# A change to a kernel

A Trainium2 kernel in raw Bass. Each change is traced through the code before it is run; then its result is given, and at the end why.

## The inputs

The reference program's inputs, by name, type and shape:

~~~text
x: float32 [6250, 128]
src: int32 [206250]
dst: int32 [206250]
edge_attr_48: float32 [206250, 48]
L0_gnn_w_self: float32 [128, 128]
L0_gnn_w_neigh: float32 [128, 128]
L0_gnn_b_neigh: float32 [128]
L1_gnn_Wl: float32 [128, 128]
L1_gnn_bl: float32 [128]
L1_gnn_Wr: float32 [128, 128]
L1_gnn_gn_weight: float32 [128]
L1_gnn_gn_bias: float32 [128]
L1_gnn_mean_scale: float32 [128]
L2_gnn_W: float32 [3, 128, 128]
L2_gnn_att_src: float32 [3, 4, 32]
L2_gnn_att_dst: float32 [3, 4, 32]
L2_gnn_bias: float32 [3, 128]
L3_gnn_u: float32 [64, 16]
L3_gnn_W1: float32 [288, 256]
L3_gnn_b1: float32 [256]
L3_gnn_W2: float32 [256, 128]
L3_gnn_b2: float32 [128]
~~~

## The kernel

This version passes the check below. Parts that the changes do not touch are left out, as marked.

~~~python
from collections import namedtuple
from contextlib import ExitStack
import concourse.bass as bass
from concourse import mybir
P = 128
D = 128
HEADS = 4
HC = D // HEADS
# ... lines 9 to 14 stand in the diff
HID = 256
ROUND = 8
GROUP = 32
TG = 7
# ... lines 19 to 21 left out
PARTS = 3
LEAD = 8
BATCH = 4
# ... lines 25 to 29 left out
UNIT = 16 // SUB
RING = 4 * UNIT
CELL_GROUP = 128 // SUB
PAIR = 2
BUFS = 4
PW = 3 * D + 2
EDGE_START = -4.0e37
FAR = -1.0e30
# ... lines 38 to 56 left out
def build_graph_network(nc, g, a, out):
    NT, NS, NB, NR, NG = g.tiles, g.slots, g.blocks, g.rows, g.groups
    NTG = NT // TG
    KB = g.cell_blocks
# ... lines 61 to 64 left out
    BW = CELLS * CELL_GROUP
    FREE = 1
# ... lines 67 to 69 left out
    table = nc.dram_tensor("row_table", [NT * P, ROW], F32).ap()
    edge_cells = nc.dram_tensor("edge_cells", [NR, 2 * P], F32).ap()
# ... lines 72 to 78 stand in the diff
    with ExitStack() as ctx:
        def sb(name, shape, dt=F32):
            return ctx.enter_context(nc.sbuf_tensor(name, shape, dt))
        def sem(name):
            return ctx.enter_context(nc.semaphore(name))
        def sems(stage, names):
# ... lines 85 to 91 stand in the diff
        taken = [0]
        def carve(size):
            taken[0] += size
# ... lines 95 to 97 left out
        H = carve(NT * ROW).rearrange("p (t w) -> p t w", w=ROW)
        acc = sb("acc", [P, NT * ROW])
# ... lines 100 to 110 left out
        degree, inv_degree, has_edge, no_edge_far, real_node, rows_before = (
            node_stat[:, k, :] for k in range(6))
        last_row = sb("last_row", [P, NT], I32)
        ident = sb("ident", [P, P])
        col256 = sb("col256", [P, 2 * P])
        col_index = col256[:, 0:P]
# ... lines 117 to 122 left out
        ones = sb("ones", [P, P])
        part_index = sb("part_index", [P, 1])
        w_self = sb("w_self", [D, D])
# ... lines 126 to 138 stand in the diff
        WEIGHTS = 2 * LAYERS * HEADS + 18 + LAYERS
        GW = TG * D
        scratch_mem = carve(SCRATCH)
        def over(start, parts, *shape):
            size = 1
            for n in shape:
                size *= n
            v = scratch_mem[0:parts, start:start + size]
            return v.rearrange("p (a b) -> p a b", a=shape[0]) if len(shape) == 2 else v
# ... lines 148 to 153 stand in the diff
        ln_coef = sb("ln_coef", [P, 2, TG])
        rest = sb("rest", [P, TG, HEADS])
# ... lines 156 to 208 left out
        CELL_HOMES, first = [], 0
# ... lines 210 to 221 left out
        taken[0] = 0
        Hp = carve(NT * PW // 2 + NT * PW % 2).bitcast(BF16)[:, 0:NT * PW].rearrange("p (t w) -> p t w", w=PW)
        cell_mem = [carve(BW // 2).bitcast(BF16) for _ in range(BUFS)]
        hot_src = carve(RING * P // 2).bitcast(BF16).rearrange("p (r e t) -> p r e t", e=P, t=PAIR)
        hot_cell = carve(RING * CELLS // 2).bitcast(BF16).rearrange("p (r e t) -> p r e t", e=CELLS, t=PAIR)
# ... lines 227 to 234 stand in the diff
        x_last_flat = big[:, 0:NT * D]
        EARLY = GROUP * ROW // D
# ... lines 237 to 247 left out
        merge = sb("merge", [P, 3, 2, NB])
# ... lines 249 to 260 left out
        parts_t = dst_parts[:, :].rearrange("p (t m h) -> p t m h", m=PARTS, h=HEADS)
        score_t = dst_score[:, :].rearrange("p (t h) -> p t h", h=HEADS)
        def flat(b):
            return bank[:, b:b + 2, :].rearrange("p a b -> p (a b)")[:, 0:TG * P]
        def cols(b, t):
# ... lines 266 to 277 stand in the diff
        tick = sem("pool_tick")
        pe_tick = sem("tensor_tick")
        dve_tick = sem("vector_tick")
        act_tick = sem("scalar_tick")
# ... lines 282 to 290 stand in the diff
                           "carry_spread bound_loaded joined x_back")
        att = sems("att", "staged picked rows_loaded turned dst_scored summed added flags0 flags1 "
                          "scored score_rows firsts ends crossed cross_rows maxima max_back shifted prob "
                          "log_scale scale_rows scale weighted used")
        att_gathered = [[sem(f"att{n}_gathered{b}") for b in range(2)] for n in range(LAYERS)]
# ... lines 296 to 314 left out
        QG = GROUP // 4
# ... lines 316 to 321 stand in the diff
                    step(it, f)
        def stored_cells(f):
            return CB + (1 if f < LEFT else 0)
        def over_groups(eng, steps):
            def run(i):
                for step, by in steps:
                    if not isinstance(i, int) or 0 <= i + by < NTG:
                        step(i + by)
            ahead = max(by for _, by in steps)
            for i in range(-ahead, 0):
                run(i)
            if NTG > ahead:
                with eng.Fori(0, NTG - ahead) as i:
                    run(i)
            for i in range(max(NTG - ahead, 0), NTG):
                run(i)
        @block.sync
        def _(sp):
# ... lines 340 to 357 left out
            for dst, src in ((w_self[:, :], a["w_self"]), (w_neigh[:, :], a["w_neigh"]),
# ... lines 359 to 361 left out
                             (w1[0:2 * EA, 1, :], a["w1"][D:D + 2 * EA, :]),
# ... lines 363 to 369 stand in the diff
                             (b1[:, :], a["b1"].rearrange("(m k) -> k m", k=P)),
                             (norm_par[:, 0, :], a["gn_weight"].unsqueeze(0).to_broadcast([P, D])),
                             (norm_par[:, 1, :], a["gn_bias"].unsqueeze(0).to_broadcast([P, D])),
                             (norm_par[:, 2, :], a["mean_scale"].unsqueeze(0).to_broadcast([P, D]))):
# ... lines 374 to 380 stand in the diff
            def store_rows(i):
                sp.dma_start(table.rearrange("(t p) w -> p t w", p=P)[:, bass.ds(i * TG, TG), :],
                             H[:, bass.ds(i * TG, TG), :]).then_inc(table_stored, 16)
# ... lines 384 to 403 left out
            def scan_loads(n, group, q):
# ... lines 405 to 407 left out
                for half in range(2):
                    sp.dma_start(ea_flag[half * EA:(half + 1) * EA, q, :, :],
                                 segment_flags[:, bass.ds(half * EH + r * SCAN, SCAN)].unsqueeze(0)
                                 .to_broadcast([EA, 2, SCAN])).then_inc(st_loaded[q], 16)
            sp.dma_start(bound[:, :], a["dst_line"][EH:EH + 2].unsqueeze(0).to_broadcast([P, 2])
                         ).then_inc(st.bound_loaded, 16)
            sp.wait_ge(d0.joined, CG + 3)
            for f in range(BUFS):
# ... lines 416 to 424 stand in the diff
                sp.dma_start(cell_mem[f], cells_of(it * BUFS + f + BUFS)).then_inc(cells_moved[f], 16)
# ... lines 426 to 437 stand in the diff
                             ).then_inc(att.rows_loaded, 16)
            def load_flags(slot, b):
                for view, col in ((start_flag, 0), (end_flag, 1)):
                    sp.dma_start(view[:, b, :].rearrange("s (h e) -> s h e", h=HEADS),
# ... lines 442 to 448 stand in the diff
            sp.wait_ge(st.x_kept, 16)
            sp.wait_ge(pre.flags_stored, 32)
            for n in range(LAYERS):
# ... lines 452 to 471 left out
                        scan_loads(n, NG - 1, q)
# ... lines 473 to 479 stand in the diff
            sp.dma_start(X_LAST[:, 0:EARLY, :], x_kept[:, 0:EARLY, :]).then_inc(st.x_back, 16)
            sp.wait_ge(att.summed, (LAYERS * NG + 2) * NBATCH)
            sp.dma_start(X_LAST[:, EARLY:NT, :], x_kept[:, EARLY:NT, :]).then_inc(st.x_back, 16)
            with sp.Fori(0, NTG) as i:
                sp.wait_ge(n3.added, i + 1 + FREE)
# ... lines 485 to 488 left out
        def _(pool):
# ... lines 490 to 516 left out
            pool.wait_ge(n1.inverted, 1)
            pool.wait_ge(pre.x_again, 16)
            pool.sem_inc(n1.turned, FREE)
            with pool.Fori(0, NTG) as i:
                scale_sums(n1, i)
# ... lines 522 to 527 stand in the diff
                scale_sums(n2, i)
                x_group = X[:, bass.ds(i * TG, TG), :]
                for m in range(PARTS):
                    pool.tensor_tensor(x_group, x_group, Hp[:, bass.ds(i * TG, TG), m * D:(m + 1) * D], ALU.add)
                    pool.drain()
# ... lines 533 to 565 left out
        def _(act):
            def root(i, base):
                act.wait_ge(ln.var, base + i + 1)
                nc.scalar.activation(ln_root[:, 1, :], ln_root[:, 0, :], ACT.Sqrt).then_inc(ln.root, 1)
            def normalise(i, base, out, rows=x_flat):
                act.wait_ge(ln.coef, base + i + 1)
                act.sem_inc(act_tick, 1)
                for t in range(TG):
                    done = nc.scalar.activation(out(t), rows[:, bass.ds(i * (TG * D) + t * D, D)], ACT.Relu,
                                                scale=ln_coef[:, 0, t:t + 1], bias=ln_coef[:, 1, t:t + 1])
                done.then_inc(ln.normed, 1)
            def to_xn(t):
                return xn_flat[:, t * D:(t + 1) * D]
            def scan_place(n, group, q):
                r = n * (NG * 2) + group * 2 + q
                act.wait_ge(st_loaded[q], 48 * (n * NG + 1) + group * 48)
                act.wait_ge(st.copied, r * 2 + 2 * FREE)
                act.sem_inc(act_tick, 1)
# ... lines 584 to 607 stand in the diff
            for batch in range(-(-2 * KB // 16)):
                first, last = 16 * batch, min(16 * (batch + 1), 2 * KB)
# ... lines 610 to 630 left out
            def scan_copy(n, group, q, m):
# ... lines 632 to 635 left out
                nc.scalar.copy(ea_out[:, q, :, :, (1 - m) * EA:(2 - m) * EA],
                               bank[:, 0, 0:SCAN_CHUNKS * 2 * EA].rearrange("p (c s f) -> p s c f",
                                                                           s=2, f=EA)).then_inc(st.copied, 1)
                if m == 1:
                    act.wait_ge(st.copied, r * 2 + 2 + 2 * FREE)
                    act.sem_inc(act_tick, 1)
                    for half in range(2):
# ... lines 643 to 655 stand in the diff
                nc.scalar.activation(acc_t[:, bass.ds(i * TG, TG), 0:D], by_tile(flat(4)), ACT.Gelu
                                     ).then_inc(n2.gelu, 1)
# ... lines 658 to 779 left out
        def _(pe):
# ... lines 781 to 871 left out
            for k in range(2):
                pe.wait_ge(d0.folded, CG + 2 + k)
                pe.wait_ge(d0.added, CG + 2 + k)
                combine(D + 1).then_inc(d0.joined, 1)
# ... lines 876 to 882 stand in the diff
                                       .rearrange("p o d -> p (o d)"), ident_bf[:, :],
                                       start=m == 0, stop=m == PARTS - 1)
                mm.then_inc(s.turned, 1)
                pe.wait_ge(s.scaled, i + 1)
                for t in range(TG):
# ... lines 888 to 913 stand in the diff
                pe.wait_ge(d1.folded, it * BUFS + f + 1)
                second_stage(f, f % 2, range(NT // 2), 3 * D)
                pe.wait_ge(d1.folded, it * BUFS + f + 2)
                pe.wait_ge(d1.added, it * BUFS + f + 1)
                combine(D).then_inc(d1.joined, 1)
                second_stage(f, f % 2, range(NT // 2, NT), 3 * D).then_inc(d1.summed, 1)
# ... lines 920 to 922 left out
# ... lines 923 to 933 stand in the diff
                    mm = pe.matmul(bank[:, 6 + k, 0:D], ones[:, :], sums[:, t, :], start=t == 0, stop=t == TG - 1)
                mm.then_inc(n2.colsum, 1)
            def table_turn(ready, base, k, i):
                pe.wait_ge(ready, base + i + 1)
                if not (isinstance(i, int) and i == 0):
                    pe.wait_ge(tab.copied, k * NTG + i)
                    pe.sem_inc(pe_tick, 1)
                for t in range(TG):
                    mm = pe.transpose(cols(0, t), xn[:, t, :], ident[:, :])
# ... lines 943 to 962 stand in the diff
            for n in range(LAYERS):
                def score_quarter(j, slot):
                    _, at = nc.values_load_multi_w_load_instructions(
# ... lines 966 to 1035 left out
                def pe_group(it, b, head, ahead):
# ... lines 1037 to 1060 left out
                    if ahead:
# ... lines 1062 to 1067 stand in the diff
                turn_crossings(n * NG)
# ... lines 1069 to 1111 left out
        def _(dve):
            def then():
                dve.drain()
# ... lines 1115 to 1225 left out
            def norm_coef(i, base):
                dve.wait_ge(ln.normed, base + i + FREE)
                dve.wait_ge(ln.root, base + i + 1)
                dve.reciprocal(ln_coef[:, 0, :], ln_root[:, 1, :])
                then()
                dve.scalar_tensor_tensor(out=ln_coef[:, 1, :], in0=ln_mean_var[:, :, 0], scalar=-1.0,
                                         in1=ln_coef[:, 0, :], op0=ALU.mult, op1=ALU.mult).then_inc(ln.coef, 1)
# ... lines 1233 to 1253 left out
            for first, n, rows in CELL_HOMES:
                done = dve.tensor_tensor(rows[:, :, 0:P], rows[:, :, 0:P],
                                         tmp[:, first:first + n].unsqueeze(2).to_broadcast([P, n, P]), ALU.subtract)
            done.then_inc(pre.keyed, 1)
            part_rows(NTG - 1, 0)
# ... lines 1259 to 1265 stand in the diff
            dve.wait_ge(pre.rows_gathered, 16 * NB)
# ... lines 1267 to 1376 left out
            def join_streams():
# ... lines 1378 to 1382 left out
                with dve.Fori(0, NTG) as i:
# ... lines 1384 to 1394 left out
                    dve.tensor_tensor(rows[:, :, EA:2 * EA], rows[:, :, EA:2 * EA], bound_part, ALU.max
# ... lines 1396 to 1406 stand in the diff
                x_group = X[:, bass.ds(i * TG, TG), :]
                dve.tensor_tensor(x_group, x_group, by_tile(flat(4)), ALU.add).then_inc(n1.taken, 1)
# ... lines 1409 to 1412 left out
            with dve.Fori(0, NTG - 1) as i:
                join_first(i + 1)
# ... lines 1415 to 1428 stand in the diff
            then()
            dve.tensor_copy(last_row[:, :], rows_before)
# ... lines 1431 to 1435 left out
            dve.tensor_scalar(on_bound[:, 0, :], real_node, bound_f[:, 0:1], bound_f[:, 2:3], ALU.is_equal, ALU.mult)
# ... lines 1437 to 1466 stand in the diff
                put_sum(group + 2, (d1.joined, group + 1), (d1.added, group + 1), D)
                fold(group + 2, f % 2, (d1.summed, group + 1), D).then_inc(d1.folded, 1)
# ... lines 1469 to 1472 left out
            dve.wait_ge(d1.added, CG + 2)
            def mask_padding():
                for t in range(g.nodes // P, NT):
                    done = dve.tensor_scalar(acc_t[:, t, 0:D], acc_t[:, t, 0:D], real_node[:, t:t + 1], None, ALU.mult)
# ... lines 1477 to 1485 stand in the diff
                return dve.tensor_tensor(xc[:, :, :], xc[:, :, :], acc_t[:, bass.ds(i * TG, TG), 0:D], ALU.add)
            def sum_f_before_last(i):
                if not (isinstance(i, int) and i == NTG - 1):
# ... lines 1489 to 1495 stand in the diff
            sum_f(NTG - 1).then_inc(n2.gathered_sums, 1)
            dve.wait_ge(n2.colsum, 1)
# ... lines 1498 to 1519 left out
            for i in range(max(NTG - 2, 0), NTG):
                then()
                sums = sum_squares(i)
                sums.then_inc(n2.summed if i < NTG - 1 else n2.gathered_sums, 1)
            dve.wait_ge(n2.colsum, 2)
            dve.tensor_scalar(tr_b[:, 1, :], bank[:, 7, 0:D], 1.0 / g.nodes, EPS, ALU.mult, ALU.add
                              ).then_inc(n2.colvar, 1)
            dve.wait_ge(n2.colroot, 1)
            dve.reciprocal(tr_b[:, 1, :], tr_b[:, 3, :])
            then()
# ... lines 1530 to 1558 stand in the diff
            dve.memset(log_scale[:, :], 0.0)
# ... lines 1560 to 1566 left out
            for n in range(LAYERS):
# ... lines 1568 to 1722 left out
                def weigh_sums(i):
                    sums = heads(acc_t[:, bass.ds(i * TG, TG), :])[:, :, :, 0:HC]
                    dve.tensor_tensor(sums, sums, att_w[:, 4, bass.ds(i * TG, TG), :].unsqueeze(3)
                                      .to_broadcast([P, TG, HEADS, HC]), ALU.mult)
                    own = xc[:, :, :].rearrange("p t (h c) -> p t h c", h=HEADS)
                    dve.tensor_tensor(own, heads(H[:, bass.ds(i * TG, TG), :])[:, :, :, 0:HC],
# ... lines 1729 to 1737 stand in the diff
# ... lines 1738 to 1742 left out
                if n < LAYERS - 1:
                    def elu_next(i):
# ... lines 1745 to 1751 stand in the diff
                elu(i, xc[:, :, :]).then_inc(n3.elu, 1)
# ... lines 1753 to 1824 left out
~~~

## The check

Each version is built for the chip and then run in the instruction-level simulator with its race detector on. The run must end, and the outputs must be finite and agree with the reference within bounds. A version can fail by a data race, a semaphore race, a deadlock, NaN or inf, wrong values, a read of memory that it has not written, or a refusal by the build. The simulator fills memory that was never written with NaN and refuses most reads of bytes that still belong to an earlier tile. The race detector takes semaphore waits and drains, with what follows from them, as order. Queue order serves between TensorE's matmuls and transposes, except in the row-tile case below; on another engine it does not order a compute instruction's write after an earlier compute instruction's read, whatever the distance. It also counts as data races, when nothing orders them, two engines on one PSUM bank and 32-partition quadrant, reads included; two matmuls from different row tiles of one tiling mode into one bank and quadrant; and two Pool instructions in which different Q7 cores both read or both write the same 16 partitions, the cores being counted from each operand's start partition. A wait on an engine's compute instruction covers its earlier compute instructions. Most reads of SBUF or PSUM bytes last written under another tensor's name are refused, padding included.

## Change 1, to the kernel above

~~~diff
--- before.py
+++ after.py
@@ -9,6 +9,7 @@
 HW = HC + 1
 AW = HEADS * HW
 ROW = AW + HEADS
+TW = ROW + HEADS
 LAYERS = 3
 EA = 48
 UD = 16
@@ -72,7 +73,8 @@
     cell_rows = nc.dram_tensor("cell_rows", [CG, P, BW], BF16).ap()
     change_rows = nc.dram_tensor("change_rows", [NR, P + 1], F32).ap()
     dst_rows = nc.dram_tensor("dst_rows", [NR + GROUP, P], BF16).ap()
-    slot_masks = nc.dram_tensor("slot_masks", [3, NR + GROUP], F32).ap()
+    MASK_ROWS = NB + 1
+    slot_masks = nc.dram_tensor("slot_masks", [3, MASK_ROWS * P + 1], F32).ap()
     segment_flags = nc.dram_tensor("segment_flags", [2, NR * P], BF16).ap()
     x_saved = nc.dram_tensor("x_saved", [NT * P, D], F32).ap()
     edge_stats = nc.dram_tensor("edge_stats", [NR * P, 2 * EA], F32).ap()
@@ -85,7 +87,7 @@
             return namedtuple(stage, names)(*[sem(f"{stage}_{n}") for n in names.split()])
         ctx.enter_context(nc.allow_non_contiguous_dma(reason="tables of indices, a few KB"))
         bank = ctx.enter_context(nc.psum_tensor("bank", [P, 8, 512], F32))
-        SCRATCH = 6 * TG * D + 3 * TG * EA
+        SCRATCH = 6 * TG * D + max(3 * TG * EA, TG * D)
         DENSE = NT * PW // 2 + 1 + BUFS * BW // 2 + RING * (P + CELLS) // 2 + 2 * P + D + 2
         ARENA = max(NT * ROW + 2 * GROUP * ROW + GROUP * P + SCRATCH, DENSE)
         arena = sb("arena", [P, ARENA])
@@ -126,13 +128,17 @@
         w_neigh = sb("w_neigh", [D, D])
         w_l = sb("w_l", [D, D])
         w_r = sb("w_r", [D, D])
-        w_att = sb("w_att", [D, LAYERS, D + 2 * HEADS])
+        w_att = sb("w_att", [D, LAYERS, D])
         att_vec = sb("att_vec", [D, LAYERS, 2 * HEADS])
         w1 = sb("w1", [P, 4, HID])
         w2 = sb("w2", [P, 2, D])
-        bias_row = sb("bias_row", [1, D])
+        bias_row = sb("bias_row", [PARTS, D])
+        bias_parts = sb("bias_parts", [PARTS, D], BF16)
+        part_ones = sb("part_ones", [PARTS, P], BF16)
         node_bias = sb("node_bias", [P, 2, D])
-        att_bias = sb("att_bias", [P, LAYERS, D])
+        att_bias = sb("att_bias", [PARTS, LAYERS, D])
+        w_tab = sb("w_tab", [D, LAYERS, TW])
+        tab_bias = sb("tab_bias", [PARTS, LAYERS, TW], BF16)
         norm_par = sb("norm_par", [P, 3, D])
         u0 = sb("u0", [UD, 1])
         b1 = sb("b1", [P, 2])
@@ -148,6 +154,14 @@
         xc, sq, xn, tr_a, tr_b = (over(n * GW, P, TG, D) for n in range(5))
         tr_c = over(5 * GW, EA, TG, P)
         cat = over(6 * GW, P, TG, 3 * EA)
+        tr_d, tr_e = (over(n * GW, P, TG, D) for n in (5, 6))
+        att_part = scratch_mem[0:PARTS, 0:PARTS * LAYERS * D // 2].bitcast(BF16).rearrange(
+            "p (m n d) -> p m n d", m=PARTS, n=LAYERS)
+        att_own = over(2 * GW, PARTS, LAYERS, D)
+        bias_own = over(2 * GW + LAYERS * D, PARTS, D)
+        bias_part = scratch_mem[0:PARTS, PARTS * LAYERS * D // 2:PARTS * (LAYERS + 1) * D // 2].bitcast(BF16).rearrange(
+            "p (m d) -> p m d", m=PARTS)
+        turned_own, turned_mean = (tr_a, tr_d), (tr_b, tr_e)
         ln_stats = sb("ln_stats", [P, TG, 6])
         ln_mean_var = sb("ln_mean_var", [P, TG, 2])
         ln_root = sb("ln_root", [P, 2, TG])
@@ -227,8 +241,11 @@
         place = carve(2 * P)
         folded = carve(D + 2)
         assert taken[0] <= ARENA
-        masks_row = scratch_mem[0:1, 0:3 * (NR + GROUP)].rearrange("p (m n) -> p m n", m=3)
-        line_a, line_b, line_c, line_d = (acc[0:1, n * NR:(n + 1) * NR] for n in range(4))
+        mask_rows = cell_mem[0][0:3 * MASK_ROWS, 0:2 * P].bitcast(F32)
+        one_down, one_over = (place[:, n * P:(n + 1) * P] for n in range(2))
+        ends_before = bank[:, 7, P:P + 2 * NB].rearrange("p (m k) -> p m k", m=2)
+        mask_cols = sb("mask_cols", [P, 3, MASK_ROWS])
+        prev_ends = sb("prev_ends", [P, 2, NB])
         end_cols = sb("end_cols", [P, 2, NB])
         att_w = big[:, NT * D:NT * (D + 6 * HEADS)].rearrange("p (m t h) -> p m t h", m=6, h=HEADS)
         X_LAST = big[:, 0:NT * D].rearrange("p (t d) -> p t d", d=D)
@@ -266,12 +283,21 @@
             return bank[:, b + t // 4, (t % 4) * P:(t % 4 + 1) * P]
         def by_tile(v):
             return v.rearrange("p (t d) -> p t d", t=TG)
+        def table_cols(i, t):
+            b = 2 + 3 * (i % 2)
+            return bank[:, b + t // 3, t % 3 * TW:(t % 3 + 1) * TW]
+        def table_banks(i):
+            b = 2 + 3 * (i % 2)
+            return (((0, 6), bank[:, b:b + 2, 0:3 * TW].rearrange("p b (t w) -> p b t w", w=TW)),
+                    ((6, TG), bank[:, b + 2:b + 3, 0:TW].rearrange("p b (t w) -> p b t w", w=TW)))
+        def by_bank(v, size):
+            return v.rearrange("p (b t) w -> p b t w", b=2 if size == 6 else 1)
         rows_a = bank[:, 0:4, :].rearrange("p a b -> p (a b)")
         rows_b = bank[:, 4:8, :].rearrange("p a b -> p (a b)")
         pre = sems("pre", "x_loaded weights_loaded tables_loaded zeroed iota merged kept prefixed spread cells_made "
                           "cells_stored dst_kept dst_stored indexed cells_gathered rows_gathered keyed turned_c copied_c "
                           "split turned copied_a copied_b edge_flags flags_stored changes changes_stored "
-                          "w_made w_kept ends_turned masks_ready masks_stored "
+                          "w_made w_kept shifts_made masks_ready masks_turned masks_kept masks_stored "
                           "x_again")
         d0 = sems("d0", "begun made cells kept moved0 moved1 moved2 moved3 summed folded joined added keyed")
         d1 = sems("d1", "summed folded joined added")
@@ -282,9 +308,9 @@
         table_stored = sem("table_stored")
         ln = sems("ln", "var root coef normed")
         tab = sems("tab", "turned copied product rows parts")
-        n1 = sems("n1", "degrees inverted prefixed prefix_used scaled turned copied product taken joined")
+        n1 = sems("n1", "degrees inverted prefixed cleared scaled turned copied product taken joined")
         n2 = sems("n2", "scaled turned copied product gelu joined gathered_sums colsum centred squares "
-                        "summed colvar colroot norm_ready x_done")
+                        "summed colvar colroot norm_ready x_done bias_split")
         n3 = sems("n3", "scored weights weighed summed joined elu next turned copied hidden relu "
                         "product added stats_gathered stored")
         st = sems("stats", "x_kept loaded0 loaded1 placed scanned turned copied stored0 stored1 carried "
@@ -316,6 +342,11 @@
         LAST_REAL = g.chunks + NT - 1 - (NG - 1) * GROUP
         assert 0 < LAST_REAL <= GROUP and g.nodes < NT * P
         block = ctx.enter_context(nc.Block())
+        def each_group(steps):
+            for i in range(-max(by for _, by in steps), NTG):
+                for step, by in steps:
+                    if 0 <= i + by < NTG:
+                        step(i + by)
         def cell_groups(eng, rounds, step):
             with eng.Fori(0, rounds) as it:
                 for f in range(BUFS):
@@ -363,7 +394,7 @@
                              (w1[0:EA, 2, :], a["w1"][D + 2 * EA:D + 3 * EA, :]),
                              (w1[0:UD, 3, :], a["w1"][D + 3 * EA:D + 3 * EA + UD, :]),
                              (w2[:, :, :], a["w2"].rearrange("(m k) n -> k m n", k=P)),
-                             (bias_row[:, :], a["b_l"].unsqueeze(0)),
+                             (bias_row[:, :], a["b_l"].unsqueeze(0).to_broadcast([PARTS, D])),
                              (node_bias[:, 0, :], a["b_neigh"].unsqueeze(0).to_broadcast([P, D])),
                              (node_bias[:, 1, :], a["b2"].unsqueeze(0).to_broadcast([P, D])),
                              (u0[:, :], a["u"][0, :].unsqueeze(1)),
@@ -374,7 +405,7 @@
                 sp.dma_start(dst, src).then_inc(pre.weights_loaded, 16)
                 weights += 1
             for n in range(LAYERS):
-                sp.dma_start(att_bias[:, n, :], a["att_bias"][n, :].unsqueeze(0).to_broadcast([P, D])
+                sp.dma_start(att_bias[:, n, :], a["att_bias"][n, :].unsqueeze(0).to_broadcast([PARTS, D])
                              ).then_inc(pre.weights_loaded, 16)
                 weights += 1
             assert weights == WEIGHTS
@@ -416,9 +447,7 @@
                 sp.wait_ge(cells_moved[f], 16 * (stored_cells(f) + FREE))
             for f in range(BUFS - 1):
                 sp.dma_start(cell_mem[f], cells_of(f)).then_inc(cells_moved[f], 16)
-            sp.wait_ge(pre.masks_ready, 1)
-            sp.dma_start(slot_masks.unsqueeze(0), masks_row).then_inc(pre.masks_stored, 16)
-            sp.wait_ge(pre.masks_stored, 16)
+            sp.wait_ge(d1.folded, 2)
             sp.dma_start(cell_mem[BUFS - 1], cells_of(BUFS - 1)).then_inc(cells_moved[BUFS - 1], 16)
             def load_cells(it, f):
                 sp.wait_ge(d1.summed, it * BUFS + f + 1)
@@ -426,12 +455,17 @@
             cell_groups(sp, CB - 1, load_cells)
             for f in range(LEFT):
                 load_cells(CB - 1, f)
+            sp.wait_ge(pre.masks_kept, 1)
+            for m in range(3):
+                begin = 1 if m < 2 else 0
+                sp.dma_start(slot_masks[m, begin:begin + MASK_ROWS * P].rearrange("(k q) -> k q", q=P),
+                             mask_rows[m * MASK_ROWS:(m + 1) * MASK_ROWS, :]).then_inc(pre.masks_stored, 16)
+            sp.wait_ge(pre.masks_stored, 48)
             with sp.Fori(0, NTG) as i:
                 sp.wait_ge(tab.rows, 0 * NTG + i + 1 + FREE)
-                sp.wait_ge(tab.parts, 0 * NTG + i + 1 + FREE)
                 store_rows(i)
             sp.wait_ge(pre.changes_stored, 16)
-            sp.wait_ge(pre.masks_stored, 16)
+            sp.wait_ge(pre.masks_stored, 48)
             sp.wait_ge(pre.dst_stored, 32)
             def load_dst(slot):
                 sp.dma_start(pick_t, dst_rows[bass.ds(slot, GROUP), :].unsqueeze(0).to_broadcast([P, GROUP, P])
@@ -442,7 +476,7 @@
                                  change_rows[bass.ds(slot, GROUP), col:col + P].unsqueeze(1)
                                  .to_broadcast([GROUP, HEADS, P])).then_inc(att_flags[b], 16)
                 sp.dma_start(masks[:, b, :, :],
-                             slot_masks[:, bass.ds(slot, GROUP + 1)].unsqueeze(0)
+                             slot_masks[:, bass.ds(slot + 1, GROUP + 1)].unsqueeze(0)
                              .to_broadcast([HEADS, 3, GROUP + 1])).then_inc(att_flags[b], 16)
             sp.wait_ge(ln.normed, 3 * NTG + FREE)
             sp.dma_start(x_saved.rearrange("(t p) d -> p t d", p=P), X[:, :, :]).then_inc(st.x_kept, 16)
@@ -473,7 +507,6 @@
                 if n < LAYERS - 1:
                     with sp.Fori(0, NTG) as i:
                         sp.wait_ge(tab.rows, (n + 1) * NTG + i + 1 + FREE)
-                        sp.wait_ge(tab.parts, (n + 1) * NTG + i + 1 + FREE)
                         store_rows(i)
             x_kept = x_saved.rearrange("(t p) d -> p t d", p=P)
             sp.wait_ge(att.summed, (LAYERS * NG + 1) * NBATCH)
@@ -522,6 +555,9 @@
                 x_group = X[:, bass.ds(i * TG, TG), :]
                 pool.tensor_tensor(x_group, x_group, node_bias[:, 0, :].unsqueeze(1).to_broadcast([P, TG, D]),
                                    ALU.add).then_inc(n1.joined, 1)
+            pool.wait_ge(n1.turned, 2 * NTG + FREE)
+            pool.drain()
+            pool.memset(acc[:, :], 0.0).then_inc(n1.cleared, 1)
             pool.wait_ge(d1.added, CG + 2)
             pool.sem_inc(n2.turned, FREE)
             with pool.Fori(0, NTG) as i:
@@ -584,24 +620,30 @@
                 nc.scalar.copy(ea_now, ea_in[:, q, :]).then_inc(st.placed, 1)
             def keep_turned(s, i):
                 act.wait_ge(s.turned, 2 * i + 1 + FREE)
-                nc.scalar.copy(tr_a[:, :, :], by_tile(flat(0))).then_inc(s.copied, 1)
+                if i >= 2:
+                    act.wait_ge(s.product, i - 1)
+                nc.scalar.copy(turned_own[i % 2][:, :, :], by_tile(flat(0))).then_inc(s.copied, 1)
                 act.wait_ge(s.turned, 2 * i + 2 + FREE)
-                nc.scalar.copy(tr_b[:, :, :], by_tile(flat(2))).then_inc(s.copied, 1)
+                nc.scalar.copy(turned_mean[i % 2][:, :, :], by_tile(flat(2))).then_inc(s.copied, 1)
             def table_out(k, i):
                 act.wait_ge(tab.product, k * NTG + i + 1)
                 act.sem_inc(act_tick, 1)
-                nc.scalar.copy(H[:, bass.ds(i * TG, TG), 0:AW].rearrange("p t (h c) -> p t h c",
-                                                                         h=HEADS)[:, :, :, 0:HC],
-                               flat(2).rearrange("p (t h c) -> p t h c", t=TG, h=HEADS)).then_inc(tab.rows, 1)
+                for (first, last), sums in table_banks(i):
+                    done = nc.scalar.copy(by_bank(H[:, i * TG + first:i * TG + last, :], last - first),
+                                          sums[:, :, :, 0:ROW])
+                done.then_inc(tab.rows, 1)
             def table_turned(k, i):
+                turned = turned_own[i % 2][:, :, :]
                 act.wait_ge(tab.turned, k * NTG + i + 1)
+                if i >= 2:
+                    act.wait_ge(tab.product, k * NTG + i - 1)
                 if k == 0:
-                    nc.scalar.copy(tr_a[:, :, :], by_tile(flat(0))).then_inc(tab.copied, 1)
+                    nc.scalar.copy(turned, by_tile(flat(0))).then_inc(tab.copied, 1)
                 else:
-                    nc.scalar.activation(tr_a[:, :, :], by_tile(flat(0)), ACT.Identity,
+                    nc.scalar.activation(turned, by_tile(flat(0)), ACT.Identity,
                                          bias=minus_one[:, 0:1]).then_inc(tab.copied, 1)
             def table_stage(k, first):
-                over_groups(act, ((first, 2), (lambda i: table_out(k, i), 0), (lambda i: table_turned(k, i), 1)))
+                each_group(((first, 2), (lambda i: table_turned(k, i), 1), (lambda i: table_out(k, i), 0)))
             with act.Fori(0, NTG) as i:
                 root(i, 0)
                 normalise(i, 0, to_xn)
@@ -643,13 +685,10 @@
                         act.dma_start(edge_stats.rearrange("(c e) w -> e c w", e=P)[
                             :, bass.ds(half * (NR // 2) + r * SCAN_CHUNKS, SCAN_CHUNKS), :],
                             ea_out[:, q, half, :, :]).then_inc(st_stored[q], 16)
-            keep_turned(n1, 0)
-            with act.Fori(0, NTG - 1) as i:
-                keep_turned(n1, i + 1)
-                root(i, NTG)
-                normalise(i, NTG, to_xn)
-            root(NTG - 1, NTG)
-            normalise(NTG - 1, NTG, to_xn)
+            each_group(((lambda i: keep_turned(n1, i), 2), (lambda i: root(i, NTG), 0),
+                        (lambda i: normalise(i, NTG, to_xn), 0)))
+            act.wait_ge(pre.masks_turned, 1)
+            nc.scalar.copy(mask_rows[:, :], bank[0:3 * MASK_ROWS, 7, 2 * P:3 * P]).then_inc(pre.masks_kept, 1)
             def gelu(i):
                 act.wait_ge(n2.product, i + 1)
                 act.sem_inc(act_tick, 1)
@@ -876,7 +915,15 @@
             pe.wait_ge(n1.degrees, 1)
             pe.matmul(bank[:, 7, 0:NT], tri[:, :], degree, start=True, stop=True)
             pe.matmul(bank[:, 7, 64:64 + NT], ones[:, :], degree, start=True, stop=True).then_inc(n1.prefixed, 1)
+            pe.wait_ge(pre.shifts_made, 1)
+            for m in range(2):
+                pe.matmul(ends_before[:, m, 0:1], one_down, end_cols[:, m, 0:1], start=True, stop=True)
+                pe.matmul(ends_before[:, m, 1:NB], one_down, end_cols[:, m, 1:NB], start=True, stop=False)
+                pe.matmul(ends_before[:, m, 1:NB], one_over, end_cols[:, m, 0:NB - 1], start=False, stop=True
+                          ).then_inc(n1.prefixed, 1)
             def turn_two(s, i):
+                if i:
+                    pe.wait_ge(s.copied, 2 * i)
                 for t in range(TG):
                     for m in range(PARTS):
                         mm = pe.matmul(cols(0, t), Hp[:, bass.ds(i * TG + t, 1), m * D:(m + 1) * D]
@@ -888,26 +935,18 @@
                     mm = pe.transpose(cols(2, t), sq[:, t, :], ident[:, :])
                 mm.then_inc(s.turned, 1)
             def two_products(s, i, taken, w_own, w_mean, bias):
+                own, mean = turned_own[i % 2], turned_mean[i % 2]
                 pe.wait_ge(s.copied, 2 * i + 2)
                 pe.wait_ge(taken, i + FREE)
                 for t in range(TG):
-                    pe.matmul(cols(4, t), tr_a[:, t, :], w_own, start=True, stop=False)
-                    mm = pe.matmul(cols(4, t), tr_b[:, t, :], w_mean, start=False, stop=bias is None)
                     if bias is not None:
-                        mm = pe.matmul(cols(4, t), ones[0:1, :], bias, start=False, stop=True)
+                        pe.matmul(cols(4, t), part_ones[:, :], bias, start=True, stop=False)
+                    pe.matmul(cols(4, t), own[:, t, :], w_own, start=bias is None, stop=False)
+                    mm = pe.matmul(cols(4, t), mean[:, t, :], w_mean, start=False, stop=True)
                 mm.then_inc(s.product, 1)
             pe.sem_inc(n1.taken, FREE)
-            with pe.Fori(0, NTG) as i:
-                turn_two(n1, i)
-                two_products(n1, i, n1.taken, w_self[:, :], w_neigh[:, :], None)
-            pe.wait_ge(n1.prefix_used, 1)
-            for k in range(NB):
-                pe.matmul(rows_a[0:1, k * P:(k + 1) * P], end_cols[:, 0, k:k + 1], ident[:, :],
-                          start=True, stop=True).then_inc(pre.ends_turned, 1)
-            for k in range(NB):
-                pe.matmul(rows_b[0:1, k * P:(k + 1) * P], end_cols[:, 1, k:k + 1], ident[:, :],
-                          start=True, stop=True).then_inc(pre.ends_turned, 1)
-            pe.wait_ge(pre.masks_ready, 1)
+            each_group(((lambda i: turn_two(n1, i), 1),
+                        (lambda i: two_products(n1, i, n1.taken, w_self[:, :], w_neigh[:, :], None), 0)))
             pe.wait_ge(d1.folded, 2)
             def sum_cells(it, f):
                 pe.wait_ge(cells_moved[f], it * 16 + 16 * (stored_cells(f) + FREE + 1))
@@ -923,11 +962,14 @@
             pe.wait_ge(d1.folded, CG + 2)
             pe.wait_ge(d1.added, CG + 1)
             combine(D).then_inc(d1.joined, 1)
+            pe.wait_ge(pre.masks_ready, 1)
+            pe.transpose(bank[0:3 * MASK_ROWS, 7, 2 * P:3 * P], mask_cols[:, :, :].rearrange("p m k -> p (m k)"),
+                         ident[:, :]).then_inc(pre.masks_turned, 1)
             pe.wait_ge(d1.added, CG + 2)
             pe.sem_inc(n2.gelu, FREE)
-            with pe.Fori(0, NTG) as i:
-                turn_two(n2, i)
-                two_products(n2, i, n2.gelu, w_r[:, :], w_l[:, :], bias_row[:, :])
+            pe.wait_ge(n2.bias_split, 1)
+            each_group(((lambda i: turn_two(n2, i), 1),
+                        (lambda i: two_products(n2, i, n2.gelu, w_r[:, :], w_l[:, :], bias_parts[:, :]), 0)))
             for k, sums in enumerate((xc, xn)):
                 pe.wait_ge(n2.gathered_sums, k + 1)
                 for t in range(TG):
@@ -943,20 +985,15 @@
                 mm.then_inc(tab.turned, 1)
             def table_product(k, i, n):
                 pe.wait_ge(tab.copied, k * NTG + i + 1)
-                pe.wait_ge(tab.rows, k * NTG + i + FREE)
-                pe.wait_ge(tab.parts, k * NTG + i + FREE)
+                if i >= 2:
+                    pe.wait_ge(tab.rows, k * NTG + i - 1 + FREE)
+                    pe.wait_ge(tab.parts, k * NTG + i - 1 + FREE)
                 for t in range(TG):
-                    pe.matmul(cols(2, t), tr_a[:, t, :], w_att[:, n, 0:D], start=True, stop=True)
-                for t in range(TG):
-                    mm = pe.matmul(bank[:, 4, t * 2 * HEADS:(t + 1) * 2 * HEADS], tr_a[:, t, :],
-                                   w_att[:, n, D:D + 2 * HEADS], start=True, stop=True)
+                    pe.matmul(table_cols(i, t), part_ones[:, :], tab_bias[:, n, :], start=True, stop=False)
+                    mm = pe.matmul(table_cols(i, t), turned_own[i % 2][:, t, :], w_tab[:, n, :], start=False, stop=True)
                 mm.then_inc(tab.product, 1)
             def table_rows(ready, base, k, n):
-                table_turn(ready, base, k, 0)
-                with pe.Fori(0, NTG - 1) as i:
-                    table_turn(ready, base, k, i + 1)
-                    table_product(k, i, n)
-                table_product(k, NTG - 1, n)
+                each_group(((lambda i: table_turn(ready, base, k, i), 1), (lambda i: table_product(k, i, n), 0)))
             pe.sem_inc(tab.rows, FREE)
             pe.sem_inc(tab.parts, FREE)
             table_rows(ln.normed, 2 * NTG + FREE, 0, 0)
@@ -1062,6 +1099,7 @@
                         score_some(5, QG, slot, (G + 2) * 2)
                     if n < STATS_LAYERS:
                         scan_turn(n, g, 1, 1)
+                pe.wait_ge(tab.parts, (n + 1) * NTG + FREE)
                 score_some(0, QG, 0, n * NG * 2)
                 turn_scores(n * NG)
                 turn_ends(n * NG)
@@ -1259,7 +1297,8 @@
             dve.wait_ge(pre.w_made, LAYERS)
             dve.tensor_copy(w_turned[:, :, :], bank[:, 0:LAYERS, 0:P]).then_inc(pre.w_kept, 1)
             dve.wait_ge(pre.w_made, 2 * LAYERS + 2)
-            dve.tensor_copy(w_att[:, :, D:D + 2 * HEADS], bank[:, 4:4 + LAYERS, 0:2 * HEADS])
+            dve.memset(w_tab[:, :, 0:AW], 0.0)
+            dve.tensor_copy(w_tab[:, :, AW:TW], bank[:, 4:4 + LAYERS, 0:2 * HEADS])
             dve.tensor_tensor(b1[:, :], b1[:, :], bank[:, 7, 0:2], ALU.add).then_inc(pre.w_kept, 1)
             dve.memset(minus_one[:, :], -1.0)
             dve.tensor_scalar(minus_part[:, :], part_index[:, :], -1.0, None, ALU.mult)
@@ -1396,11 +1435,45 @@
                                       ).then_inc(st.joined, 1)
                     then()
             dve.tensor_copy(degree, acc_t[:, :, D]).then_inc(n1.degrees, 1)
+            dve.memset(part_ones[:, :], 1.0)
+            dve.memset(bias_own[:, :], 0.0)
+            dve.tensor_copy(bias_part[:, 0, :], bias_row[:, :])
+            dve.tensor_scalar(one_down, col_index[:, :], -1.0, part_index[:, 0:1], ALU.add, ALU.is_equal)
+            dve.tensor_scalar(one_over, col_index[:, :], float(P - 1), part_index[:, 0:1], ALU.add, ALU.is_equal
+                              ).then_inc(pre.shifts_made, 1)
             then()
             dve.tensor_scalar(inv_degree, degree, 1.0, None, ALU.max)
             dve.tensor_scalar(has_edge, degree, 1.0, None, ALU.min)
             then()
             dve.reciprocal(inv_degree, inv_degree).then_inc(n1.inverted, 1)
+            for m in range(PARTS):
+                if m:
+                    dve.tensor_tensor(bias_row[:, :], bias_row[:, :], bias_part[:, m - 1, :], ALU.subtract)
+                    then()
+                    dve.tensor_copy(bias_part[:, m, :], bias_row[:, :])
+                    then()
+                dve.scalar_tensor_tensor(out=bias_own[:, :], in0=bias_part[:, m, :], scalar=ident[0:PARTS, m:m + 1],
+                                         in1=bias_own[:, :], op0=ALU.mult, op1=ALU.add)
+                then()
+            dve.tensor_copy(bias_parts[:, :], bias_own[:, :])
+            dve.memset(att_own[:, :, :], 0.0)
+            dve.memset(tab_bias[:, :, :], 0.0)
+            dve.tensor_copy(w_tab[:, :, 0:AW].rearrange("k n (h c) -> k n h c", h=HEADS)[:, :, :, 0:HC],
+                            w_att[:, :, :].rearrange("k n (h c) -> k n h c", h=HEADS))
+            for m in range(PARTS):
+                if m:
+                    dve.tensor_tensor(att_bias[:, :, :], att_bias[:, :, :], att_part[:, m - 1, :, :], ALU.subtract)
+                    then()
+                dve.tensor_copy(att_part[:, m, :, :], att_bias[:, :, :])
+                then()
+                dve.scalar_tensor_tensor(out=att_own[:, :, :], in0=att_part[:, m, :, :], scalar=ident[0:PARTS, m:m + 1],
+                                         in1=att_own[:, :, :], op0=ALU.mult, op1=ALU.add)
+                then()
+            bias_heads = tab_bias[:, :, 0:AW].rearrange("k n (h c) -> k n h c", h=HEADS)
+            dve.tensor_copy(bias_heads[:, :, :, 0:HC], att_own[:, :, :].rearrange("k n (h c) -> k n h c", h=HEADS))
+            dve.memset(bias_heads[0:1, :, :, HC], 1.0)
+            then()
+            dve.sem_inc(n2.bias_split, 1)
             def join_first(i):
                 dve.wait_ge(n1.joined, i + 1)
                 dve.wait_ge(n1.product, i + 1)
@@ -1415,14 +1488,20 @@
                 part_rows(i, NTG)
                 norm_coef(i + 1, NTG)
             part_rows(NTG - 1, NTG)
+            dve.wait_ge(n1.prefixed, 3)
+            dve.wait_ge(n1.cleared, 1)
+            dve.memset(place[:, :], 0.0)
+            dve.memset(folded[:, :], 0.0).then_inc(d1.folded, 2)
+            dve.sem_inc(d1.added, 1)
             dve.tensor_scalar(no_edge_far, has_edge, 1.0, -FAR, ALU.subtract, ALU.mult)
+            dve.wait_ge(n1.prefixed, 3)
             dve.tensor_copy(real_node, bank[:, 7, 64:64 + NT])
             then()
             dve.tensor_tensor_scan(rows_before, ones[:, 0:NT], real_node, -1.0, ALU.mult, ALU.add)
             then()
             dve.tensor_tensor(rows_before, rows_before, real_node, ALU.subtract)
             then()
-            dve.tensor_tensor(rows_before, rows_before, bank[:, 7, 0:NT], ALU.add).then_inc(n1.prefix_used, 1)
+            dve.tensor_tensor(rows_before, rows_before, bank[:, 7, 0:NT], ALU.add)
             then()
             dve.tensor_scalar(rows_before, rows_before, 0.0, None, ALU.max)
             dve.tensor_copy(real_node, iota_nodes[:, :])
@@ -1437,30 +1516,22 @@
             then()
             dve.tensor_scalar(on_bound[:, 1, :], on_bound[:, 0, :], 1.0, -EDGE_FAR, ALU.subtract, ALU.mult)
             dve.tensor_scalar(real_node, real_node, float(g.nodes), None, ALU.is_lt)
-            dve.wait_ge(pre.ends_turned, 2 * NB)
-            dve.memset(masks_row, FAR)
-            dve.memset(line_a, 0.0)
-            dve.memset(line_b, 0.0)
-            then()
-            dve.tensor_copy(line_c, rows_a[0:1, 0:NR])
-            dve.tensor_copy(line_d, rows_b[0:1, 0:NR])
-            then()
-            dve.tensor_tensor(line_a[:, 1:NR], line_c[:, 1:NR], line_d[:, 0:NR - 1], ALU.is_equal)
-            dve.tensor_tensor(line_b[:, 0:NR], line_c, line_d, ALU.is_equal)
-            then()
-            dve.tensor_tensor(line_c, line_a[:, 0:NR], line_b[:, 0:NR], ALU.mult)
-            dve.tensor_tensor(line_d[:, 0:NR - 1], line_a[:, 1:NR], line_b[:, 0:NR - 1], ALU.mult)
-            then()
-            dve.tensor_scalar(masks_row[:, 0, 0:NR], line_a[:, 0:NR], 1.0, -FAR, ALU.subtract, ALU.mult)
-            dve.tensor_scalar(masks_row[:, 1, 0:NR], line_c, 1.0, -FAR, ALU.subtract, ALU.mult)
-            dve.tensor_scalar(masks_row[:, 2, 0:NR - 1], line_d[:, 0:NR - 1], 1.0, -FAR, ALU.subtract, ALU.mult
-                              ).then_inc(pre.masks_ready, 1)
-            dve.wait_ge(pre.masks_stored, 16)
-            then()
-            dve.memset(acc[:, :], 0.0)
-            dve.memset(place[:, :], 0.0)
-            dve.memset(folded[:, :], 0.0).then_inc(d1.folded, 2)
-            dve.sem_inc(d1.added, 1)
+            dve.tensor_copy(prev_ends[:, :, :], ends_before)
+            dve.memset(mask_cols[:, :, :], FAR)
+            then()
+            same, single, single_before, through, back_through = (merge[:, n // 2, n % 2, :] for n in range(5))
+            dve.tensor_tensor(same, end_cols[:, 0, :], prev_ends[:, 1, :], ALU.is_equal)
+            dve.tensor_tensor(single, end_cols[:, 0, :], end_cols[:, 1, :], ALU.is_equal)
+            dve.tensor_tensor(single_before, prev_ends[:, 0, :], prev_ends[:, 1, :], ALU.is_equal)
+            then()
+            dve.memset(same[0:1, 0:1], 0.0)
+            then()
+            dve.tensor_tensor(through, same, single, ALU.mult)
+            dve.tensor_tensor(back_through, same, single_before, ALU.mult)
+            then()
+            for m, joined in enumerate((same, through, back_through)):
+                done = dve.tensor_scalar(mask_cols[:, m, 0:NB], joined, 1.0, -FAR, ALU.subtract, ALU.mult)
+            done.then_inc(pre.masks_ready, 1)
             then()
             def join_cells(it, f):
                 group = it * BUFS + f
@@ -1477,9 +1548,11 @@
                 return done
             def keep_both(i):
                 dve.wait_ge(n2.turned, 2 * i + 1 + FREE)
-                dve.tensor_copy(tr_a[:, :, :], by_tile(flat(0))).then_inc(n2.copied, 1)
+                if i >= 2:
+                    dve.wait_ge(n2.product, i - 1)
+                dve.tensor_copy(turned_own[i % 2][:, :, :], by_tile(flat(0))).then_inc(n2.copied, 1)
                 dve.wait_ge(n2.turned, 2 * i + 2 + FREE)
-                dve.tensor_copy(tr_b[:, :, :], by_tile(flat(2))).then_inc(n2.copied, 1)
+                dve.tensor_copy(turned_mean[i % 2][:, :, :], by_tile(flat(2))).then_inc(n2.copied, 1)
             def sum_f(i):
                 dve.wait_ge(n2.gelu, i + 1 + FREE)
                 dve.sem_inc(dve_tick, 1)
@@ -1489,7 +1562,7 @@
                     sum_f(i)
                     then()
             dve.memset(xc[:, :, :], 0.0)
-            over_groups(dve, ((keep_both, 1), (sum_f_before_last, 0)))
+            each_group(((keep_both, 2), (sum_f_before_last, 0)))
             dve.wait_ge(n2.gelu, NTG + FREE)
             mask_padding()
             then()
@@ -1530,29 +1603,26 @@
             dve.tensor_tensor(tr_b[:, 0, :], tr_b[:, 1, :], norm_par[:, 0, :], ALU.mult).then_inc(n2.norm_ready, 1)
             then()
             def table_parts(k, i):
-                scores = bank[:, 4, 0:TG * 2 * HEADS].rearrange("p (t h) -> p t h", t=TG)
-                dst_scores = scores[:, :, HEADS:2 * HEADS]
                 dve.wait_ge(tab.product, k * NTG + i + 1)
                 dve.sem_inc(dve_tick, 1)
-                dve.tensor_copy(score_t[:, bass.ds(i * TG, TG), :], dst_scores)
-                dve.tensor_copy(H[:, bass.ds(i * TG, TG), AW:ROW], scores[:, :, 0:HEADS])
-                dve.tensor_copy(H[:, bass.ds(i * TG, TG), 0:AW].rearrange(
-                    "p t (h c) -> p t h c", h=HEADS)[:, :, :, HC],
-                    ones[:, 0:TG * HEADS].rearrange("p (t h) -> p t h", t=TG))
-                dve.tensor_copy(rest[:, :, :], dst_scores)
-                dve.tensor_copy(parts_t[:, bass.ds(i * TG, TG), 0, :], dst_scores).then_inc(tab.parts, 1)
+                mine = score_t[:, i * TG:(i + 1) * TG, :]
+                for (first, last), sums in table_banks(i):
+                    dve.tensor_copy(by_bank(score_t[:, i * TG + first:i * TG + last, :], last - first),
+                                    sums[:, :, :, ROW:TW])
+                then()
+                dve.tensor_copy(parts_t[:, i * TG:(i + 1) * TG, 0, :], mine)
                 for part_no in range(1, PARTS):
                     then()
-                    dve.tensor_tensor(rest[:, :, :], rest[:, :, :],
-                                      parts_t[:, bass.ds(i * TG, TG), part_no - 1, :], ALU.subtract)
-                    then()
-                    done = dve.tensor_copy(parts_t[:, bass.ds(i * TG, TG), part_no, :], rest[:, :, :])
-                then()
+                    dve.tensor_tensor(rest[:, :, :], mine if part_no == 1 else rest[:, :, :],
+                                      parts_t[:, i * TG:(i + 1) * TG, part_no - 1, :], ALU.subtract)
+                    then()
+                    done = dve.tensor_copy(parts_t[:, i * TG:(i + 1) * TG, part_no, :], rest[:, :, :])
+                done.then_inc(tab.parts, 1)
             def normed(i):
                 dve.wait_ge(n2.x_done, i + 1)
                 dve.sem_inc(dve_tick, 1)
                 norm_var(i)
-            over_groups(dve, ((normed, 2), (lambda i: norm_coef(i, 2 * NTG), 2), (lambda i: table_parts(0, i), 0)))
+            each_group(((normed, 2), (lambda i: norm_coef(i, 2 * NTG), 2), (lambda i: table_parts(0, i), 0)))
             dve.wait_ge(tab.rows, NTG + FREE)
             dve.memset(acc[:, :], 0.0)
             dve.memset(cross[:, :, :], 0.0)
@@ -1729,9 +1799,6 @@
                                       att_w[:, 5, bass.ds(i * TG, TG), :].unsqueeze(3)
                                       .to_broadcast([P, TG, HEADS, HC]), ALU.mult)
                     then()
-                    dve.tensor_tensor(xc[:, :, :], xc[:, :, :],
-                                      att_bias[:, n, :].unsqueeze(1).to_broadcast([P, TG, D]), ALU.add)
-                    then()
                     done = dve.tensor_tensor(H[:, bass.ds(i * TG, TG), 0:D].rearrange("p t (h c) -> p t h c", h=HEADS),
                                              sums, xc[:, :, :].rearrange("p t (h c) -> p t h c", h=HEADS), ALU.add)
                     done.then_inc(n3.summed, 1)
@@ -1745,7 +1812,7 @@
                         if not (isinstance(i, int) and i == 0):
                             dve.wait_ge(tab.turned, (n + 1) * NTG + i)
                         elu(i, xn[:, :, :]).then_inc(n3.elu, 1)
-                    over_groups(dve, ((elu_next, 2), (weigh_sums, 3), (lambda i: table_parts(n + 1, i), 0)))
+                    each_group(((elu_next, 2), (weigh_sums, 3), (lambda i: table_parts(n + 1, i), 0)))
                     dve.wait_ge(tab.rows, (n + 2) * NTG + FREE)
             def mlp_rows(i):
                 x_group = X_LAST[:, bass.ds(i * TG, TG), :]
~~~

### Trace

1. The diff, in order.
 - Constants: `TW = ROW + HEADS`. HC=32, HW=33, AW=132, ROW=136, TW=140.
 - `slot_masks` is reshaped, and SCRATCH gains room for a seventh group buffer.
 - New weight tiles: `w_tab`, `tab_bias`, `bias_parts`, `part_ones`. `bias_row` and `att_bias` shrink to PARTS partitions.
 - Scratch overlays: `tr_d`, `tr_e`, `att_part`, `att_own`, `bias_own`, `bias_part`. `turned_own` and `turned_mean` become pairs.
 - Masks: built in columns (`mask_cols`, `prev_ends`) through bank 7, then `mask_rows` in `cell_mem[0]`.
 - PSUM views `table_cols` and `table_banks` use banks 2-4 or 5-7.
 - Semaphores: `shifts_made`, `masks_turned`, `masks_kept`, `cleared` and `bias_split` are added; `ends_turned` and `prefix_used` go.
 - Loops: `each_group` unrolls n1 loops on PE and ACT, n2 loops on PE and DVE, and the table stages on all three.
 - Pool now clears `acc`. SP stores the masks later and no longer waits on `tab.parts` before `store_rows`. DVE loses the `att_bias` add.

2. Bias split. `bias_part[:, 0, :]` and `bias_own` are written before `then()`. For m=0 the product follows that drain. For m=1 `bias_row` is reduced, then drained, then copied to part 1, then drained. The identity column `ident[0:PARTS, m:m+1]` puts part m on partition m. Summing with `part_ones` over K=3 restores the bias on every row. Do `att_part` and `bias_part` collide? They take words 0-575 and 576-767 of `xc`; `att_own` and `bias_own` take words 0-383 and 384-511 of `xn`. They are disjoint, and the PE waits `n2.bias_split` after a drain. Whether Pool's `scale_sums` touches `xc` stands in omitted lines; the printed transpose reads `sq`.

3. Prefix matmuls. `n1.prefixed` gets 1 from the degree sums and 1 for each m, so 3 in all; DVE waits for 3. In bank 7 each group closes before the next opens: column 0 alone, then columns 1 to NB-1 as start then accumulate. The Trainium skill's PSUM page says `first_mm` clears written-bits, not data, so the closed columns keep their sums. DVE overwrites `place` only after `prefixed` reaches 3, so `one_down` and `one_over` are finished with.

4. Clearing `acc`. Pool waits `n1.turned` >= 2*NTG+FREE, drains, and memsets with `n1.cleared`. DVE waits for that before `d1.folded` rises by 2. The degree copy from `acc_t` precedes `n1.inverted`, which Pool waited for. Closed.

5. n1 pipeline on PE: turn(0); turn(1), product(0); turn(2), product(1). `turn_two(1)` waits `copied` 2 and product(0) also waits `copied` 2; ACT's `keep_turned(0)` gives both. ACT runs keep(0), keep(1), then keep(2), which waits `product` >= 1; the PE reaches product(0) before turn(2) and does not need keep(2) for it. At the end, product(NTG-1) needs only `copied` 2*NTG. No cycle appears. Slot i%2 is rewritten only after product(i-2).

6. Mask turn. The PE transposes after `masks_ready`, ACT copies after `masks_turned`, SP stores three pieces after `masks_kept` and waits 48. `cell_mem[0]` has been summed by then, as the PE passed the last fold. Could the cell sums use bank 7 while DVE still reads `ends_before`, now that `d1.folded` rises earlier? The banks of `second_stage` and `combine` are in omitted lines; this stays open.

7. Table products. For i=0, `table_cols` gives base bank 2: t=0..2 in bank 2, t=3..5 in bank 3, t=6 in bank 4. For i=1 the base is 5: banks 5, 6, 7. Three tiles take 420 of 512 columns, so each output stays in one bank. Each tile's bias matmul has `start=True` and its weight matmul `stop=True` before the next tile begins. For i=2 the PE waits `tab.rows` and `tab.parts` at k*NTG+1+FREE, so tile group 0 has been read before banks 2-4 are rewritten. The PE against its readers is ordered.

8. The two readers against each other. ACT's `table_out(k, i)` runs `act.wait_ge(tab.product, k * NTG + i + 1)` and then copies `sums[:, :, :, 0:ROW]` from both entries of `table_banks(i)`. DVE's `table_parts(k, i)` runs `dve.wait_ge(tab.product, k * NTG + i + 1)` and copies `sums[:, :, :, ROW:TW]` from the same entries. For k=0, i=0 both wait for `tab.product` 1 and both read banks 2-3, then bank 4, on all 128 partitions. The columns differ (0-135 against 136-139 of each tile), but the bank and quadrants are the same.

9. Does some other wait order them? `table_out` has no wait on `tab.parts`; `table_parts` has none on `tab.rows`. `act_tick` and `dve_tick` are only incremented there, by each engine for itself. At trip 0 DVE runs normed(2), norm_coef(2), table_parts(0); ACT runs first(2), table_turned(1), table_out(0). ACT's normalise part can depend on DVE's norm_coef(2), but that precedes table_parts(0). `table_turned(1)` waits only on the PE. A middle trip, i=3, has the same shape on banks 5-7. At the last trip the look-ahead steps drop out and both engines wait only for the final product. `tab.rows` and `tab.parts` meet again only at the PE, or at DVE after all parts (`dve.wait_ge(tab.rows, NTG + FREE)`).

10. Was that so before? ACT used `flat(2)`, banks 2-3, while DVE read `bank[:, 4, ...]`. Merging the score columns into the row product removed that separation. The PSUM page states that ScalarE-read with VectorE-read on one bank and quadrant raises the collision even at disjoint columns, and the check counts reads.

11. Remaining places. The SP store dropping `tab.parts` is sound because ACT now writes all 136 columns of H, the ones coming from `tab_bias`. `rest` and `parts_t` are drained between their steps. `score_some` has a new wait on `tab.parts` for all NTG groups, which DVE supplies without needing the scores.

12. Weighing. The waits examined form no deadlock, and the row and bias arithmetic holds. The fault sure from printed lines is the unordered pair of reads by ACT and DVE in banks 2-4 at table group 0, repeated for every group. The bank 7 question in step 6 would be of the same kind. The forecast is a PSUM bank conflict reported as a data race.

Verdict before the run: it fails with a data race (chance of passing: 4 in 100).

### Result

The version failed with a data race.

~~~text
PsumBankConflict: PSUM bank conflict (core 0): DVE READ(bank) and the earlier Activation READ(bank) both use PSUM bank 2, partitions 0-31, and nothing orders them: the earlier instruction is Activation instruction #776 and engine DVE is only synchronized with Activation instructions through #767.
Prior Instruction I-19365 : ACT TensorCopy out=[dt.float32@arena_set:[[26004, 128], [1, 816]]] in=[dt.float32@bank_set+1024:[[4096, 128], [512, 2], [140, 3], [1, 136]]] 
Current Instruction I-87291 : DVE TensorCopy out=[dt.float32@dst_score_set:[[196, 128], [1, 24]]] in=[dt.float32@bank_set+1160:[[4096, 128], [512, 2], [140, 3], [1, 4]]] 
~~~

## Trying a fix

Steps 8 and 9 found this. Current I-87291 is DVE's `table_parts` copy of 4 columns; prior I-19365 is ACT's `table_out` copy of 136, both in bank 2. DVE is synchronized only through #767, short of #776. Ordering the pair once in `table_parts` covers every group.

~~~diff
--- before.py
+++ after.py
@@ -1605,4 +1605,5 @@
             def table_parts(k, i):
                 dve.wait_ge(tab.product, k * NTG + i + 1)
+                dve.wait_ge(tab.rows, k * NTG + i + 1 + FREE)
                 dve.sem_inc(dve_tick, 1)
                 mine = score_t[:, i * TG:(i + 1) * TG, :]
~~~

`tab.rows` rises after ACT's second copy, so both bank entries are free when DVE reads. ACT's next group uses the other three banks, and the PE waits for `tab.parts` before reuse. ACT's `table_out(i)` needs only DVE steps placed before `table_parts(i)`, so no cycle shows. The new wait adds no increment. The main risk is a later fault in the attention layers or the final stages, which the first stop hid. Chance of passing: 80 in 100.

The patched version passed the check.

The run confirms that the added wait closes the reported conflict, and no hidden fault showed; the patched version was not run on a chip. It cures the fault in both uses of `table_parts`. It gives up the overlap of the two engines' reads within a group, but keeps the merged columns and alternating banks. The wait on `tab.product` above it is now implied. The printed code shows no second place to mend.

## Why change 1 failed

The check's rule decides the case: two engines on one PSUM bank and quadrant need an order even when both read. Before, ACT read `flat(2)`, banks 2 and 3, while DVE read bank 4, so separate banks protected them. On trn2 the kernel's results would be at risk when the reads overlap: the Trainium skill's PSUM page measures this pairing as `PSUM_COLLISION`, disjoint columns included, with mostly wrong data read.

The trace in hindsight. The forecast before the failing run was right, and steps 8, 9 and 10 decide it.

Step 1 is false in two places. `bias_row` does not shrink but grows from 1 partition to PARTS; only `att_bias` shrinks. SCRATCH gains no room, since `3 * TG * EA` (1008) already exceeds `TG * D` (896). Step 5 is false where product(NTG-1) needs only `copied`: `two_products` also runs `pe.wait_ge(taken, i + FREE)`. None of these bears on the fault.

Step 2 leaves Pool's use of `xc` to omitted lines, and step 6 leaves the bank 7 question to the omitted `second_stage` and `combine`. The patch touches neither, and the patched version passed, so the check finds no fault there. Step 12's view that the waits form no deadlock agrees with that pass.

To carry over. When a change packs results that two engines evacuate into one PSUM bank and 32-partition quadrant, check that the two readers are ordered against each other and not only against the matmul, for two reads that overlap in time collide there even at disjoint columns.
